# A change to a kernel

A Trainium2 kernel in raw Bass. Each change is traced through the code before it is run; then its result is given, and at the end why.

## The inputs

The reference program's inputs, by name, type and shape:

~~~text
x: float32 [32, 64, 256]
ctx_2048: float32 [32, 64, 256]
L0_attn_w_q: float32 [256, 2048]
L0_attn_b_q: float32 [2048]
L0_attn_w_k: float32 [256, 2048]
L0_attn_b_k: float32 [2048]
L0_attn_w_v: float32 [256, 2048]
L0_attn_b_v: float32 [2048]
L0_attn_w_o: float32 [2048, 256]
L0_attn_b_o: float32 [256]
L0_xattn_w: float32 [256]
L0_xattn_u: float32 [256]
L0_ffn_gate_w: float32 [16, 256]
L0_ffn_expert_up_w: float32 [16, 352, 256]
L0_ffn_expert_down_w: float32 [16, 256, 176]
L0_ffn_shared_up_w: float32 [704, 256]
L0_ffn_shared_down_w: float32 [256, 352]
L1_attn_Wq: float32 [256, 256]
L1_attn_Wk: float32 [256, 256]
L1_attn_Wv: float32 [256, 256]
L1_attn_Wout: float32 [256, 256]
L1_attn_lambda_q1: float32 [8]
L1_attn_lambda_k1: float32 [8]
L1_attn_lambda_q2: float32 [8]
L1_attn_lambda_k2: float32 [8]
L1_attn_rms_weight: float32 [16]
L1_xattn_decay: float32 []
L1_xattn_W_in: float32 [256, 256]
L1_xattn_b_in: float32 [256]
L1_xattn_W_out: float32 [256, 256]
L1_xattn_b_out: float32 [256]
L1_xattn_gamma: float32 [256]
L1_xattn_beta: float32 [256]
L1_ffn_weight: float32 [256, 256]
L1_ffn_rram_variation: float32 [256, 256]
~~~

## The kernel

This version passes the check below. Parts that the changes do not touch are left out, as marked.

~~~python
import math
import numpy as np
import concourse.bass as bass
from concourse import mybir
from contextlib import ExitStack
BATCH, SEQ, DIM = 32, 64, 256
P = 128
KC = DIM // P
TOK = 256
NBLK = BATCH * SEQ // TOK
TC = TOK // P
BB = TOK // SEQ
NEG = -1e38
H0, D0 = 16, 128
GH = 4
# ... lines 16 to 20 left out
NEXP, IEXP = 16, 176
TOPK = 4
ROWS_X = BATCH * SEQ + P
XW = DIM + 16
LAST = NBLK - 1
HALF = IEXP // 2
NCH = BATCH * SEQ // P
# ... lines 28 to 34 stand in the diff
USUB = 8
NUNIT = SUB // USUB * TC
LAMBDA_INIT = 0.8 - 0.6 * float(np.exp(-0.3 * 12))
# ... lines 38 to 42 left out
class Chain:
    def __init__(self, eng, sem, block, per_block, first=0):
        self.eng, self.sem, self.per, self.n = eng, sem, per_block, 0
# ... lines 46 to 50 left out
    def also(self, ins):
        self.n += 1
        ins.then_inc(self.sem, 1)
    def end(self):
        assert self.n == self.per, (self.n, self.per)
def wait(eng, sem, count):
    if isinstance(count, int) and count <= 0:
        return
    eng.wait_ge(sem, count)
def memory(nc, st):
    f32, f32r, bf16, i32 = mybir.dt.float32, mybir.dt.float32r, mybir.dt.bfloat16, mybir.dt.int32
    T = {}
# ... lines 63 to 86 left out
    end = place(G0, ("stat", [P, TC, 6]), ("mv", [P, TC, 2]), ("rstd", [P, TC]), ("half", [P, TC]),
# ... lines 88 to 91 left out
                ("csum", [P, NSEQ]), ("zero", [P, XW]), ("gate_w", [P, KC, NEXP]),
                ("tri16", [P, 2 * P], bf16), ("base0", [P, NEXP]), ("base", [P, NEXP]),
                ("lg", [P, TC, NEXP]), ("r2", [P, 5, TC]), ("gpad", [P, TC, 16]),
                ("grep", [P, TC, 16]), ("gtop", [P, TC, 8]), ("gsel", [P, TC, 8]),
                ("gmask", [P, TC, 4]), ("epad", [P, TC, 24]), ("erep", [P, TC, 24]),
# ... lines 97 to 103 stand in the diff
                ("sh_dn", [HALF, 2, 2, DIM]))
    end = place(up0, ("up_hi", [P, NEXP, KC, 2 * IEXP], f32r), ("up_lo", [P, NEXP, KC, 2 * IEXP], f32r),
                ("down", [HALF, NEXP, 2, DIM]))
    assert end <= Q0
    end = place(Q0, ("e_stage", [P, NSTG_E, KC * 2 * IEXP]))
    assert end <= M0
    end = place(M0, ("et_hi", [P, 2, KC * P], f32r), ("et_lo", [P, 2, KC * P], f32r),
                ("act_e", [P, 2, IEXP]), ("act_t", [HALF, 2, 2 * P]), ("y_sb", [P, NYS, DIM]),
                ("x2e", [P, 2, DIM]), ("xe", [P, NXE, XW]))
# ... lines 113 to 116 left out
    end = place(W0, ("x3", [P, 5, TC, DIM]))
    assert end <= up0
    end = place(up0, ("x4", [P, 2, TC, DIM]), ("n1", [P, TC, DIM]), ("att", [P, TC, DIM]),
                ("xt1", [P, KC, TOK]), ("att_t", [P, KC, TOK]), ("bc", [P, TC, DIM]), ("ob", [P, TC, DIM]),
# ... lines 121 to 127 stand in the diff
                ("wq_b", [P, KC, DIM]), ("wq_r", [P, KC, DIM]))
    assert end <= R0
    end = place(R0, ("gamma_r", [P, DIM]), ("beta_r", [P, DIM]), ("sum_b", [BATCH, 2, DIM]),
                ("sum_rows", [BATCH, DIM]), ("sum_c0", [P, KC, BATCH]), ("sum_c1", [P, KC, BATCH]),
                ("sum_t", [BATCH, 1]), ("rope_t", [P, 2, SEQ]), ("circ", [P, P]),
                ("bd_mask", [P, USUB]), ("rms_c", [P, 1]), ("lam", [P, 4, D1]), ("lam_s", [P, 4]),
                ("neg_lam", [P, 1]), ("half1", [P, 2 * H1]), ("nstat", [P, 5, TC, 6]),
                ("nmv", [P, 5, TC, 2]), ("nrs", [P, 5, TC]), ("nbias", [P, 5, TC]), ("zero_c", [P, TC]),
                ("rmx", [P, 2, USUB]), ("nmx", [P, 2, USUB]), ("rs", [P, 2, TC, SUB]), ("rin", [P, TC, SUB]), ("ss", [P, 2 * H1]), ("ssr", [P, 2 * H1]),
                ("keep1", [P, 2 * H1]), ("v_w", [P, KC, DIM]))
    assert end <= C0
    end = place(C0, ("ffn_w", [P, 3, KC, DIM], bf16), ("wo_w", [P, KC, DIM]))
    assert end <= G0
    T["banks"] = [st.enter_context(nc.psum_tensor(f"bank{n}", [P, 512], f32)) for n in range(8)]
# ... lines 142 to 148 stand in the diff
    mid_blk = x_mid.rearrange("(i c p) d -> i p c d", c=TC, p=P)
    csum_blk = ctx_sum.rearrange("p (i g) -> i p g", i=NBLK)
    ctx_blk = ctx_ch.rearrange("(k p) (i t) -> i p k t", p=P, t=TOK)
    GW = GH * D0
    (w_hi, w_lo, wo_hi, wo_lo, v, qk, shifted, probs, pt, at_hi, at_lo, xt_hi, xt_lo, xin, xres,
     mask16, bo_row, b_col, xn, x1, xg, xgt, terms, kch, decay, top, vch, ident, ident16) = (
        T[n] for n in """w_hi w_lo wo_hi wo_lo v qk shifted probs pt at_hi at_lo xt_hi xt_lo xin
        xres mask16 bo_row b_col xn x1 xg xgt terms kch decay top vch ident ident16""".split())
    (stat, mv, rstd, half, kstat, kmv, krstd, gstat, gmv, grstd, rowmax, rowsum, rowinv, wu, keep,
     time_w, total_w, csum, zero) = (
        T[n] for n in """stat mv rstd half kstat kmv krstd gstat gmv grstd rowmax rowsum rowinv wu
        keep time_w total_w csum zero""".split())
    (gate_w, tri16, base0, base, lg, r2, gpad, grep, gtop, gsel, gmask, epad, erep, etop, esel, cw,
     chosen, chosen16, rowid, rtop, same, slot, share, tab, tab_f, cnt_i, jcol, ids, fill_i) = (
        T[n] for n in """gate_w tri16 base0 base lg r2 gpad grep gtop gsel gmask epad erep etop esel
        cw chosen chosen16 rowid rtop same slot share tab tab_f cnt_i jcol ids fill_i""".split())
    expd = shifted
    E2V, E2, EV, E, A, A2 = range(6)
# ... lines 167 to 231 left out
    d_zero = sem("d_zero")
    d_tok = sem("d_tok")
    d_scat = sem("d_scat")
    id_set = sem("id_set")
# ... lines 236 to 249 left out
    share_ready = sem("share_ready")
# ... lines 251 to 267 left out
    def sync(sp):
# ... lines 269 to 308 left out
        sp.dma_start(xs[1 + NEXP * ROWS_X:1 + NEXP * ROWS_X + P, :], zero[:, :]).then_inc(d_zero, 16)
# ... lines 310 to 312 left out
        sp.dma_start(ctx_total.rearrange("(a b) -> a b", a=1), total_w[0:1, :]).then_inc(d_total, 16)
        def tokens_store(i):
            sp.wait_ge(g_copied, i + 1)
            sp.dma_start(xn_t[i], xgt[:, :, :].rearrange("p k t -> p (k t)")).then_inc(d_tok, 16)
# ... lines 317 to 324 left out
    def gpsimd(pool):
        pool.memset(probs[:, :, :], 0.0).then_inc(s_set, 1)
        pool.memset(half[:, :], -0.5).then_inc(s_set, 1)
        pool.memset(xg[:, :, :, :], 0.0).then_inc(s_set, 1)
# ... lines 329 to 352 left out
        def weigh(i):
# ... lines 354 to 365 left out
            pool.tensor_tensor(csum[:, :].unsqueeze(2), top[:, :, 0:1], top[:, :, 1:2], ALU.add
# ... lines 367 to 370 left out
        def scatter(b, n):
            c, k = n // TOPK, n % TOPK
            if n == 0:
                pool.wait_ge(slots_ready, b + 1)
# ... lines 375 to 383 stand in the diff
            pool.wait_ge(d_scat, 16 * (done + 1))
        def body(i, first, last):
# ... lines 386 to 606 left out
    def scalar(act):
# ... lines 608 to 700 left out
                exps(0)
        for n in range(QKV_AT[1] + 3, QKV_AT[2]):
# ... lines 703 to 713 stand in the diff
        return {"g_copy": g_copy, "g_exp": g_exp, "wkv_k": wkv_k, "wkv_exp": wkv_exp}
    def vector(dve):
        LN_STEPS, K_STEPS, SM_STEPS, WKV_STEPS = 4, 4, 2, 15
        def stats(ch, src, dst_stat, dst_mv):
            ch.also(nc.vector.bn_stats(dst_stat[:, 0, :], src[:, 0, :]))
            ch(nc.vector.bn_stats(dst_stat[:, 1, :], src[:, 1, :]))
            nc.vector.nop(nofuse=True)
            ch.also(nc.vector.bn_aggr(dst_mv[:, 0, :], dst_stat[:, 0, :]))
# ... lines 722 to 774 left out
        def attn_lo(n, g, a):
            dve.wait_ge(at_hi_done, 2 * n + a + 1)
            for e in range(GH // 2):
                h = g * GH + a * 2 + e
                ins = nc.vector.scalar_tensor_tensor(
# ... lines 780 to 892 left out
        def g_apply(b):
            dve.wait_ge(g_rs, b + 1)
            wait(dve, d_scat, 16 * TC * TOPK * (b - 1))
# ... lines 896 to 908 left out
        def g_top(b):
# ... lines 910 to 930 left out
            for c in range(TC):
                ins = nc.vector.tensor_tensor(
# ... lines 933 to 973 left out
        def g_share(b):
# ... lines 975 to 982 left out
            nc.vector.tensor_reduce(share[:, TC * b:TC * b + TC, :], same[:, :, :, :], AX.X, ALU.add
                                    ).then_inc(share_ready, 1)
            ch.end()
        def tables():
# ... lines 987 to 989 left out
            dve.wait_ge(slots_ready, NBLK)
            dve.wait_ge(share_ready, NBLK)
# ... lines 992 to 1006 left out
            nc.vector.tensor_copy(fill_i[:, :], base[:, :]).then_inc(tab_ready, 1)
# ... lines 1008 to 1098 left out
    seen = dict(d_tok=d_tok, d_mid=d_mid, d_scat=d_scat, tab_ready=tab_ready, wo_done=wo_done,
# ... lines 1100 to 1104 left out
                g_rs=g_rs, d_zero=d_zero)
    return {"sync": sync, "gpsimd": gpsimd, "tensor": tensor, "scalar": scalar, "vector": vector}, seen
def experts(nc, T, sem, A, xn_t, x_mid, xs, yt, x_sh, w_up, w_down):
    f32, f32r = mybir.dt.float32, mybir.dt.float32r
    ALU, ACT = mybir.AluOpType, mybir.ActivationFunctionType
    (sh_hi, sh_lo, sh_dn, up_hi, up_lo, down, e_stage, xe, et_hi, et_lo, act_e, act_t, y_sb, x2e, ident,
     tab, fill_i, zero) = (T[n] for n in """sh_hi sh_lo sh_dn up_hi up_lo down e_stage xe et_hi et_lo act_e act_t y_sb
     x2e ident tab fill_i zero""".split())
    bank = T["banks"]
    p_gu = bank[0:2]
    p_y, p_xt, p_at = bank[2], bank[3], bank[4]
    at_view = p_at[0:HALF, 0:2 * P]
    d_w = [sem(f"d_w{n}") for n in range(NSTG_E)]
# ... lines 1118 to 1124 stand in the diff
    et_hi_done = sem("et_hi_done")
    et_split = sem("et_split")
# ... lines 1127 to 1134 left out
    y_out = sem("y_out")
    gone = dict(d_y=d_y, d_sh=d_sh, y_out=y_out)
# ... lines 1137 to 1142 left out
    def sync(sp, tail):
        def weights(w):
            if w >= NSTG_E:
                sp.wait_ge(up_lo_done, A_PIECES + w - NSTG_E + 1)
            e = w + NEXP if w < 2 else w - 2
            sp.dma_start(e_stage[:, w % NSTG_E, :], w_up[:, e]).then_inc(d_w[w % NSTG_E], 16)
            dst = sh_dn[:, w] if w < 2 else down[:, e]
            sp.dma_start(dst, w_down[:, e]).then_inc(d_w[w % NSTG_E], 16)
        def tokens(ch):
            b, c = ch // TC, ch % TC
            sp.wait_ge(A["d_tok"], 16 * (b + 1))
            wait(sp, et_split, ch - NDE + 1)
            sp.dma_start(xe[:, ch % NXE, 0:DIM].rearrange("p (k t) -> p k t", k=KC),
                         xn_t[b].rearrange("p (k t) -> p k t", k=KC)[:, :, c * P:c * P + P]
                         ).then_inc(d_e[ch % NDE], 16)
# ... lines 1158 to 1164 stand in the diff
            sp.dma_start(xe[:, q % NXE, :], xs[bass.ds(first, P), :]).then_inc(d_e[q % NDE], 16)
        def pad(e):
            if e == 0:
                sp.wait_ge(A["tab_ready"], 3)
                sp.wait_ge(A["d_scat"], 16 * NBLK * TC * TOPK)
            first = sp.value_load(fill_i[0:1, e:e + 1], min_val=0, max_val=NEXP * ROWS_X + 1 - P)
            sp.dma_start(xs[bass.ds(first, P), :], zero[:, :]).then_inc(d_pad[e % 2], 16)
        def residual(ch):
            wait(sp, d_sh[ch % 2], 16 * (ch // 2))
            sp.wait_ge(A["d_mid"], 16 * (ch // TC + 1))
# ... lines 1175 to 1181 stand in the diff
        weights(1)
        tokens(1)
# ... lines 1184 to 1223 left out
    def tensor(pe, tail):
# ... lines 1225 to 1229 left out
        def turn(q):
            pe.wait_ge(d_e[q % NDE], 16 * (q // NDE + 1))
# ... lines 1232 to 1264 left out
        def low(s):
# ... lines 1266 to 1271 left out
            else:
                first = last = True
                pe.wait_ge(sh_ready, NCH)
                wait(pe, y_out, s - NSH)
# ... lines 1276 to 1281 left out
        for s in range(NSTEP + 2):
# ... lines 1283 to 1293 left out
            if s == 3:
                pe.wait_ge(A["k_copied"], NBLK)
# ... lines 1296 to 1305 left out
    def scalar(act, tail):
        def weights_hi(w):
            act.wait_ge(d_w[w % NSTG_E], 32 * (w // NSTG_E + 1))
            nc.scalar.activation(expert_slot(w)[0].rearrange("p k d -> p (k d)"),
                                 e_stage[:, w % NSTG_E, :], ACT.Copy).then_inc(up_hi_done, 1)
        def x_hi(q):
            if q < NCH:
                act.wait_ge(d_e[q % NDE], 16 * (q // NDE + 1))
                src = xe[:, q % NXE, 0:DIM]
                wait(act, up_done, 2 * (q - 1))
            else:
                act.wait_ge(et_done, q - NCH + 1)
                src = p_xt[:, 0:KC * P]
                act.wait_ge(up_done, 2 * min(q - 1, NCH) + max(q - 1 - NCH, 0))
# ... lines 1320 to 1352 left out
    def vector(dve, tail):
# ... lines 1354 to 1371 left out
        def take(s):
            if s < NSH:
# ... lines 1374 to 1376 left out
                nc.vector.scalar_tensor_tensor(x2e[:, ch % 2, :], p_y[:, 0:DIM], 0.5, x2e[:, ch % 2, :],
                                               ALU.mult, ALU.add).then_inc(sh_ready, 1)
# ... lines 1379 to 1386 stand in the diff
        weights_lo(1)
        tail["k_apply"](LAST, NBLK)
# ... lines 1389 to 1425 left out
    def gpsimd(pool, tail):
# ... lines 1427 to 1435 left out
                tail["scatter"](b, n)
        tail["constants"]()
# ... lines 1438 to 1448 stand in the diff
def layer1(nc, T, sem, A, E, ctx_sum, ctx_total, summary, x_sh, yt, w_in, b_in, w_out, b_out, w_qk, w_v,
# ... lines 1450 to 1463 stand in the diff
     d sq xa hi_q""".split())
    nstat, nmv, nrs, nbias, rmx, nmx, rs, rin, ss, ssr, keep1 = (
        T[n] for n in "nstat nmv nrs nbias rmx nmx rs rin ss ssr keep1".split())
    bank = T["banks"]
# ... lines 1468 to 1470 left out
    names = """d_proj d_sum proj_done rows_t cols_ready rows_ready d_bc d_out x3_ready n1_ready a_done
        a_read b_done b_read qk_ready kbd_ready s_done mx_ready p_exp e_done e_read0 e_read1 pv_done os_ready
        d_ready abs_done ss_ready ssr_ready att_ready z_norm z_sum y_norm y_sum xq_ready lnv4
        lnr4 p_chain""".split()
    S = {n: sem("z_" + n) for n in names}
    d_x3 = [sem(f"z_d_x3{n}") for n in range(2)]
    d_yg = [sem(f"z_d_yg{n}") for n in range(2)]
# ... lines 1478 to 1480 left out
    NX3 = 5
    NPROJ = 7
    UT = [(u // 4, u // 2 % 2, u % 2) for u in range(NUNIT)]
    PA, PB = {}, {}
# ... lines 1485 to 1491 left out
    def blocks(*b):
        return all(0 <= n < NBLK for n in b)
    def units(g):
        return 0 <= g < NBLK * NUNIT
    def sync_constants(sp):
        def constants(r):
            if r == 2:
                sp.wait_ge(A["d_csum"], 16 * NBLK)
                sp.wait_ge(A["d_total"], 16)
                sp.wait_ge(A["yt_done"], NBLK)
# ... lines 1502 to 1507 left out
                for n, b in enumerate((b_in, b_out)):
                    sp.dma_start(sum_b[:, n, :], b.partition_broadcast(BATCH)).then_inc(S["d_proj"], 16)
                sp.dma_start(sum_t[:, :], ctx_total.partition_broadcast(BATCH)).then_inc(S["d_proj"], 16)
# ... lines 1511 to 1523 left out
            if r == 18:
                sp.dma_start(wq_a[:, :, :], w_ffn[:, 0]).then_inc(A["d_const"], 16)
                sp.dma_start(wq_b[:, :, :], w_ffn[:, 1]).then_inc(A["d_const"], 16)
            if r == 26:
                sp.wait_ge(S["rows_ready"], 3)
                sp.dma_start(summary, sum_rows[:, :]).then_inc(S["d_sum"], 16)
        return {"constants": constants}
    def sync(sp):
        def x3_load(b):
            if b >= NX3:
                sp.wait_ge(S["b_read"], PB["wout", b - NX3] + 1)
            if b >= 2:
                sp.wait_ge(S["x3_ready"], b - 1)
# ... lines 1537 to 1543 stand in the diff
        def summary_load(b):
            wait(sp, S["z_sum"], b)
            for s in range(2):
# ... lines 1547 to 1556 stand in the diff
        summary_load(0)
        for t in range(-1, NBLK + 3):
            if blocks(t + 3):
                y_load(t + 3)
                x3_load(t + 3)
            if blocks(t - 1) and t >= 2:
                summary_load(t - 1)
            if blocks(t - 3):
                store(t - 3)
        sp.wait_ge(S["d_out"], 16 * NBLK)
    def gpsimd_constants(pool):
        def constants():
            pool.wait_ge(A["w_lo_done"], A_PIECES + NEXP + 2)
            pool.wait_ge(A["yt_done"], NBLK)
            pool.memset(half1[:, :], -0.5).then_inc(A["s_set"], 1)
            pool.memset(T["zero_c"][:, :], 0.0).then_inc(A["s_set"], 1)
# ... lines 1573 to 1575 left out
    def gpsimd(pool):
        def power(n, b):
            pool.wait_ge(VAR[n][0], VAR[n][1] + b + 1)
            ins = pool.tensor_tensor(nrs[:, n, :], nmv[:, n, :, 1], half1[:, 0:TC], ALU.pow)
# ... lines 1580 to 1598 left out
        def rms(b):
            pool.wait_ge(S["ss_ready"], b + 1)
            pool.tensor_tensor(ssr[:, :], ss[:, :], half1[:, :], ALU.pow).then_inc(S["ssr_ready"], 1)
# ... lines 1602 to 1615 left out
        pool.memset(v_bd[:, :, :, :, :, :], 0.0).then_inc(A["s_set"], 1)
# ... lines 1617 to 1655 left out
    def tensor(pe):
        def tenant(which, name, b):
            done, read, at = (("a_done", "a_read", PA[name, b]) if which == "a"
# ... lines 1659 to 1667 left out
        def t1(b):
            pe.wait_ge(S["n1_ready"], b + 1)
            done = tenant("a", "t1", b)
            turn(p_a, n1).then_inc(done, 1)
# ... lines 1672 to 1678 left out
        def qk(b, n):
            m, which = n // 2, n % 2
            done = tenant("a", f"qk{n}", b)
# ... lines 1682 to 1686 left out
            mm.then_inc(done, 1)
# ... lines 1688 to 1722 left out
        def mix(b):
            pe.wait_ge(S["d_ready"], 2 * (b + 1))
            done = tenant("b", "circ", b)
# ... lines 1726 to 1728 left out
            mm.then_inc(done, 1)
        def attn_t(b):
            pe.wait_ge(S["att_ready"], b + 1)
            done = tenant("b", "at", b)
            turn(p_b, att).then_inc(done, 1)
        def wout(b):
            pe.wait_ge(S["b_read"], PB["at", b] + 1)
            done = tenant("b", "wout", b)
# ... lines 1737 to 1741 left out
            mm.then_inc(done, 1)
        def xq_transpose(b):
            pe.wait_ge(S["xq_ready"], b + 1)
            done = tenant("b", "xqt", b)
# ... lines 1746 to 1750 left out
            mm.then_inc(done, 1)
        def ffn(b):
            pe.wait_ge(S["b_read"], PB["xqt", b] + 1)
            done = tenant("b", "ffn", b)
# ... lines 1755 to 1760 left out
            mm.then_inc(done, 1)
# ... lines 1762 to 1788 left out
    def scalar_constants(act):
        def constants(r):
            if r == 29:
                act.wait_ge(A["time_chain"], 8 + 2)
                nc.scalar.activation(lam_s[:, 2:4], lam_s[:, 0:2], ACT.Exp).then_inc(A["keep_exp"], 1)
# ... lines 1794 to 1874 left out
    def vector_constants(dve):
        chain = Chain(dve, A["time_chain"], 0, 0, 8)
        def constants(r):
# ... lines 1878 to 1888 left out
            if r == 17:
                dve.wait_ge(S["rows_t"], 1)
                nc.vector.tensor_copy(sum_cols[1][:, :, :].rearrange("p k s -> p (k s)"),
                                      p_cols[:, 0:KC * BATCH]).then_inc(S["cols_ready"], 1)
# ... lines 1893 to 1915 left out
    def vector(dve):
        ch = Chain(dve, A["sm_chain"], 0, 0, 2 * NGRP * NBLK)
        def norm_stats(n, b, src):
            ch.also(nc.vector.bn_stats(nstat[:, n, 0, :], src[:, 0, :]))
            ch(nc.vector.bn_stats(nstat[:, n, 1, :], src[:, 1, :]))
            nc.vector.nop(nofuse=True)
            ch.also(nc.vector.bn_aggr(nmv[:, n, 0, :], nstat[:, n, 0, :]))
# ... lines 1923 to 1944 stand in the diff
            norm_stats(1, b, x3[:, b % NX3])
        def rope_qk(b, n):
# ... lines 1947 to 1952 left out
            for o in range(2):
                ins = nc.vector.tensor_tensor(
                    dst[:, o], src[:, o],
                    rope_t[:, o, :].unsqueeze(1).broadcast_to([P, BB, SEQ]), ALU.mult)
# ... lines 1957 to 1964 left out
            for hf in range(2):
                for s in range(2):
# ... lines 1967 to 1970 left out
                    ins = nc.vector.tensor_tensor(o_ap, r[rows, 0, :, s, :], r[rows, 1, :, s, :], ALU.add)
# ... lines 1972 to 2048 left out
        def ffn(b):
            dve.wait_ge(S["b_done"], PB["ffn", b] + 1)
            wait(dve, S["d_out"], 16 * b)
# ... lines 2052 to 2059 stand in the diff
                g = NUNIT * t + u
                if units(g - 2) and g % 2 == 0:
                    copy_exp(g - 2)
                if u == 1 and blocks(t - 2):
                    wout(t - 2)
                if u == 3 and blocks(t - 1):
                    scale(t - 1, 1)
                if u == 7 and blocks(t - 1):
                    rms_end(t - 1)
                if u == 7 and blocks(t):
# ... lines 2070 to 2072 left out
                if 3 <= u < 7 and blocks(t + 1):
                    rope_qk(t + 1, u - 3)
                if u == 0 and blocks(t - 3):
                    x_stats(t - 3)
                if u == 1 and blocks(t - 2):
                    z_stats(t - 2)
                if u == 2 and blocks(t - 3):
                    x_apply(t - 3)
                if u == 4 and blocks(t - 1):
                    rms(t - 1)
                if u == 5 and blocks(t - 3):
                    xq_copy(t - 3)
                if u == 5 and blocks(t - 2):
# ... lines 2086 to 2094 stand in the diff
            "sync_constants": sync_constants, "gpsimd_constants": gpsimd_constants,
            "tensor_sums": tensor_sums, "scalar_constants": scalar_constants,
            "vector_constants": vector_constants}
Z_INS = ["w_in", "b_in", "w_out", "b_out", "w_qk", "w_v", "w_wo", "lambdas", "rms_col", "gamma", "beta",
         "w_ffn", "rope", "bd_mask", "circ", "mask1"]
A_INS = ["x", "ctx_ch", "w_qkv", "w_o", "b_qkv", "b_o", "wkv_wu", "ident", "mask", "decay", "gate", "tri",
         "base", "jcol", "ids", "blank"]
def lay_out(inputs):
    f = {n: np.asarray(a) for n, a in inputs.items()}
    out = {}
    def put(name, a):
        out[name] = np.ascontiguousarray(a)
    put("x", f["x"].reshape(BATCH * SEQ, DIM))
# ... lines 2108 to 2120 left out
    put("mask", np.tile(np.where(causal, 0.0, -1e10 / SCALE0), (1, TC * GH)).astype(bf16))
    put("mask1", np.tile(np.where(causal, 0.0, -1e30), (1, USUB)).astype(bf16))
    def rows(w):
        return w.reshape(KC, P, -1).transpose(1, 0, 2)
    up = f["L0_ffn_expert_up_w"]
    shared = f["L0_ffn_shared_up_w"].reshape(2, 2, IEXP, DIM).transpose(1, 0, 2, 3).reshape(2, 2 * IEXP, DIM)
    w = np.concatenate([up, shared])
    put("w_up", w.reshape(NEXP + 2, 2 * IEXP, KC, P).transpose(3, 0, 2, 1).reshape(P, NEXP + 2, -1))
    w = np.concatenate([f["L0_ffn_expert_down_w"].transpose(0, 2, 1),
                        f["L0_ffn_shared_down_w"].T.reshape(2, IEXP, DIM)])
    put("w_down", w.reshape(NEXP + 2, 2, HALF, DIM).transpose(2, 0, 1, 3))
    put("gate", rows(f["L0_ffn_gate_w"].T))
    tri = np.concatenate([np.triu(np.ones((P, P), np.float32), 1), np.ones((P, P), np.float32)], axis=1)
# ... lines 2134 to 2141 stand in the diff
    swap = np.arange(DIM) ^ 1
    qk = [f["L1_attn_Wq"], f["L1_attn_Wq"][:, swap], f["L1_attn_Wk"], f["L1_attn_Wk"][:, swap]]
    put("w_qk", np.stack([rows(a) for a in qk], axis=1))
    put("w_v", rows(f["L1_attn_Wv"]))
    put("w_wo", rows(f["L1_attn_Wout"]))
    put("lambdas", np.concatenate([f["L1_attn_lambda_" + n] for n in ("q1", "q2", "k1", "k2")]))
    put("rms_col", np.tile(f["L1_attn_rms_weight"], P // 16).reshape(P, 1))
    put("gamma", f["L1_xattn_gamma"])
    put("beta", f["L1_xattn_beta"])
    put("w_ffn", np.stack([rows(f["L1_ffn_weight"].T), rows(f["L1_ffn_rram_variation"].T)], axis=1))
    p = np.arange(P)
    freq = (1.0 / 10000.0 ** (np.arange(0, D1, 2, dtype=np.float32) / np.float32(D1))).astype(np.float32)
    ang = freq[(p % D1) // 2][:, None] * np.arange(SEQ, dtype=np.float32)
# ... lines 2155 to 2162 left out
    put("circ", np.kron(np.eye(2), circ).astype(np.float32))
    put("decay", f["L1_xattn_decay"].reshape(1))
    put("w_in", rows(f["L1_xattn_W_in"].T))
    put("b_in", f["L1_xattn_b_in"])
    put("w_out", rows(f["L1_xattn_W_out"].T))
    put("b_out", f["L1_xattn_b_out"])
    return out
def kernel(**inputs):
# ... lines 2171 to 2173 left out
    arrays = lay_out(inputs)
    ap = {n: nc.dram_tensor(n, a.shape, mybir.dt.from_np(a.dtype), kind="ExternalInput").ap()
# ... lines 2176 to 2185 stand in the diff
    out = nc.dram_tensor("out", (BATCH * SEQ, DIM), f32, kind="ExternalOutput").ap()
    with ExitStack() as st:
        T = memory(nc, st)
# ... lines 2189 to 2195 stand in the diff
        block = st.enter_context(nc.Block())
        @block.sync
# ... lines 2198 to 2223 left out
~~~

## The check

Each version is built for the chip and then run in the instruction-level simulator with its race detector on. The run must end, and the outputs must be finite and agree with the reference within bounds. A version can fail by a data race, a semaphore race, a deadlock, NaN or inf, wrong values, a read of memory that it has not written, or a refusal by the build. The simulator fills memory that was never written with NaN and refuses most reads of bytes that still belong to an earlier tile.

## Change 1, to the kernel above

~~~diff
--- before.py
+++ after.py
@@ -28,7 +28,7 @@
 NSH = 2 * NCH
 NTILE = BATCH * SEQ * TOPK // P + NEXP
 NSTEP = NSH + NTILE
-NSTG_E, NXE, NDE, NYS = 4, 10, 4, 3
+NSTG_E, NXE, NDE, NYS = 4, 10, 4, 4
 A_PIECES, A_CONST, A_SET = 16, 5, 12
 H1, D1 = 16, 8
 SUB = 2 * H1
@@ -97,7 +97,7 @@
                 ("etop", [P, TC, 8]), ("esel", [P, TC, 8]), ("cw", [P, TC, NEXP]),
                 ("chosen", [P, TC, NEXP]), ("chosen16", [P, TC, NEXP], bf16),
                 ("rowid", [P, TC, NEXP]), ("rtop", [P, TC, 8]), ("same", [P, TC, TOPK, NEXP]),
-                ("slot", [P, NCH, TOPK], i32), ("share", [P, NCH, TOPK]), ("tab", [P, 2], i32), ("ids", [P, NCH, TOPK], i32), ("fill_i", [P, NEXP], i32),
+                ("slot", [P, NCH, TOPK], i32), ("share", [P, NCH, TOPK]), ("tab", [P, 2], i32), ("ids", [P, NCH], i32), ("fill_i", [P, NEXP], i32),
                 ("tab_f", [P, 82]), ("cnt_i", [P, NEXP], i32), ("jcol", [P, 1]))
     assert end <= nc.sbuf_usable_end, (end, nc.sbuf_usable_end)
     up0 = place(W0, ("sh_hi", [P, 2, KC, 2 * IEXP], f32r), ("sh_lo", [P, 2, KC, 2 * IEXP], f32r),
@@ -121,7 +121,7 @@
                 ("rope", [P, 2, TOK]), ("zn", [P, TC, DIM]), ("hi_q", [P, TC, DIM]), ("xa", [P, TC, DIM]),
                 ("xq", [P, TC, DIM], bf16), ("xq_t", [P, KC, TOK], bf16), ("k_bd", [P, 2, USUB, SEQ]),
                 ("ex", [P, 2, USUB, SEQ]), ("et", [P, 2, 4 * P]), ("k_st", [P, 2, 4, TC, SEQ]),
-                ("yg", [P, 2, TC, TOPK, DIM]), ("v_bd", [P, 2, TC, 2, H1, 32]),
+                ("yg", [P, 2, TC, DIM]), ("v_bd", [P, 2, TC, 2, H1, 32]),
                 ("osc", [P, TC, SUB * 16]), ("d", [P, TC, DIM]), ("sq", [P, TC * DIM]))
     assert end <= Q0
     end = place(N0, ("sum_w0", [P, KC, DIM]), ("sum_w1", [P, KC, DIM]), ("wq_a", [P, KC, DIM]),
@@ -142,7 +142,7 @@
     return T
 def attention_and_wkv(nc, T, sem, x, ctx_ch, w_qkv, w_o, b_qkv, b_o, wkv_wu, ident_h, mask_h,
                       decay_h, gate_h, tri_h, base_h, jcol_h, ids_h, blank_h,
-                      x_mid, ctx_sum, ctx_total, xn_t, xs, yt):
+                      x_mid, ctx_sum, ctx_total, xn_t, xs, yt, x_sh):
     f32, f32r, bf16 = mybir.dt.float32, mybir.dt.float32r, mybir.dt.bfloat16
     ALU, ACT, AX = mybir.AluOpType, mybir.ActivationFunctionType, mybir.AxisListType
     x_blk = x.rearrange("(i c p) d -> i p c d", c=TC, p=P)
@@ -375,9 +375,14 @@
             if b == 0 and n == 0:
                 pool.wait_ge(d_gate, 16 * 6)
             done = TC * TOPK * b + n
-            pool.tensor_copy(xg[:, b % 2, c, DIM:DIM + 1].bitcast(mybir.dt.int32),
-                             ids[:, TC * b + c, k:k + 1]).then_inc(id_set, 1)
-            pool.wait_ge(id_set, done + 1)
+            if n == 0:
+                pool.wait_ge(share_ready, b + 1)
+            if k == 0:
+                pool.tensor_copy(xg[:, b % 2, c, DIM:DIM + 1].bitcast(mybir.dt.int32),
+                                 ids[:, TC * b + c:TC * b + c + 1]).then_inc(id_set, 1)
+            pool.tensor_copy(xg[:, b % 2, c, DIM + 1:DIM + 2], share[:, TC * b + c, k:k + 1]
+                             ).then_inc(id_set, 1)
+            pool.wait_ge(id_set, done + done // TOPK + 2)
             pool.indirect_dma_start(
                 out=xs, out_offset=bass.IndirectOffsetOnAxis(ap=slot[:, TC * b + c, k:k + 1], axis=0),
                 in_=xg[:, b % 2, c, :], in_offset=None).then_inc(d_scat, 16)
@@ -703,11 +708,10 @@
             weights_hi(n)
         body(0, True, False)
         act.wait_ge(d_gate, 16 * 6)
-        for n in range(TOPK):
-            act.dma_start(yt[P + n * BATCH * SEQ:P + (n + 1) * BATCH * SEQ, :]
-                          .rearrange("(p r) d -> p r d", p=P),
-                          zero[:, 0:DIM].unsqueeze(1).broadcast_to([P, BATCH * SEQ // P, DIM])
-                          ).then_inc(d_zero, 16)
+        act.dma_start(yt.rearrange("(p r) d -> p r d", p=P),
+                      zero[:, 0:DIM].unsqueeze(1).broadcast_to([P, ROWS_X // P, DIM])
+                      ).then_inc(d_zero, 16)
+        act.dma_start(x_sh[0:P, :], zero[:, 0:DIM]).then_inc(d_zero, 16)
         body(1, False, False)
         for i in range(2, NBLK):
             body(i, False, i == LAST)
@@ -1118,7 +1122,7 @@
     d_e = [sem(f"d_e{n}") for n in range(NDE)]
     d_x2e = [sem(f"d_x2e{n}") for n in range(2)]
     d_sh = [sem(f"d_sh{n}") for n in range(2)]
-    d_y = sem("d_y")
+    d_y = [sem(f"d_y{n}") for n in range(2)]
     d_pad = [sem(f"d_pad{n}") for n in range(2)]
     up_hi_done, up_lo_done = A["w_hi_done"], A["w_lo_done"]
     et_done = sem("et_done")
@@ -1158,7 +1162,7 @@
         def rows(r):
             q = NCH + r
             wait(sp, et_split, q - NDE + 1)
-            wait(sp, d_y, 16 * (r - NXE + 1))
+            wait(sp, d_y[r % 2], 16 * ((r - NXE) // 2 + 1))
             if r < NEXP:
                 sp.wait_ge(d_pad[r % 2], 16 * (r // 2 + 1))
             first = sp.value_load(tab[r:r + 1, 0:1], min_val=0, max_val=NEXP * ROWS_X + 1)
@@ -1175,7 +1179,7 @@
             sp.dma_start(x2e[:, ch % 2, :], x_mid[ch * P:ch * P + P, :]).then_inc(d_x2e[ch % 2], 16)
         def store_shared(ch):
             sp.wait_ge(sh_ready, ch + 1)
-            sp.dma_start(x_sh[ch * P:ch * P + P, :], x2e[:, ch % 2, :]).then_inc(d_sh[ch % 2], 16)
+            sp.dma_start(x_sh[P + ch * P:2 * P + ch * P, :], x2e[:, ch % 2, :]).then_inc(d_sh[ch % 2], 16)
         sp.wait_ge(A["wo_done"], 2 * NGRP * NBLK)
         tokens(0)
         weights(0)
@@ -1379,8 +1383,10 @@
             else:
                 r = s - NSH
                 dve.wait_ge(low_done, s + 1)
-                wait(dve, d_y, 16 * (r - NYS + 1))
-                nc.vector.tensor_copy(y_sb[:, r % NYS, :], p_y[:, 0:DIM]).then_inc(y_out, 1)
+                wait(dve, d_y[r % 2], 16 * ((r - NYS) // 2 + 1))
+                nc.vector.tensor_scalar(y_sb[:, r % NYS, :], p_y[:, 0:DIM],
+                                        xe[:, (NCH + r) % NXE, DIM + 1:DIM + 2], None, ALU.mult
+                                        ).then_inc(y_out, 1)
         tail["k_stats"](LAST)
         weights_lo(0)
         x_lo(0)
@@ -1438,11 +1444,15 @@
         def store(r):
             pool.wait_ge(y_out, r + 1)
             if r == 0:
-                pool.wait_ge(A["d_zero"], 16 * (1 + TOPK))
+                pool.wait_ge(A["d_zero"], 16 * 3)
+                for n in range(2):
+                    pool.wait_ge(d_sh[n], 16 * (NCH // 2))
+            wait(pool, d_y[r % 2], 16 * (r // 2))
             pool.indirect_dma_start(
-                out=yt, out_offset=bass.IndirectOffsetOnAxis(ap=xe[:, (NCH + r) % NXE, DIM:DIM + 1].bitcast(mybir.dt.int32), axis=0),
-                in_=y_sb[:, r % NYS, :], in_offset=None).then_inc(d_y, 16)
-            pool.wait_ge(d_y, 16 * (r + 1))
+                out=(x_sh, yt)[r % 2],
+                out_offset=bass.IndirectOffsetOnAxis(
+                    ap=xe[:, (NCH + r) % NXE, DIM:DIM + 1].bitcast(mybir.dt.int32), axis=0),
+                in_=y_sb[:, r % NYS, :], in_offset=None, compute_op=ALU.add).then_inc(d_y[r % 2], 16)
         for r in range(NTILE):
             store(r)
     return {"sync": sync, "gpsimd": gpsimd, "tensor": tensor, "scalar": scalar, "vector": vector}, gone
@@ -1450,14 +1460,14 @@
            w_wo, lambdas, rms_col, gamma, beta, w_ffn, rope_h, bd_mask_h, circ_h, mask_h, out):
     f32, bf16 = mybir.dt.float32, mybir.dt.bfloat16
     ALU, ACT, AX = mybir.AluOpType, mybir.ActivationFunctionType, mybir.AxisListType
-    sh_blk = x_sh.rearrange("(i c p) d -> i p c d", c=TC, p=P)
+    sh_blk = x_sh[P:, :].rearrange("(i c p) d -> i p c d", c=TC, p=P)
     out_blk = out.rearrange("(i c p) d -> i p c d", c=TC, p=P)
-    yt_blk = yt[P:, :].rearrange("(i c p k) d -> i p c k d", c=TC, p=P, k=TOPK)
+    yt_blk = yt[P:, :].rearrange("(i c p) d -> i p c d", c=TC, p=P)
     sum_blk = summary.rearrange("(i c s) d -> i s c d", c=TC, s=2)
     (qk_w, v_w, wo_w, ffn_w, ident, ident16, mask1, rope_t, bd_mask, circ, gamma_r, beta_r, lam, lam_s,
-     neg_lam, rms_c, half1, sum_b, sum_t, sum_rows, wq_a, wq_b, wq_r, share) = (
+     neg_lam, rms_c, half1, sum_b, sum_t, sum_rows, wq_a, wq_b, wq_r) = (
         T[n] for n in """qk_w v_w wo_w ffn_w ident ident16 mask1 rope_t bd_mask circ gamma_r beta_r lam
-        lam_s neg_lam rms_c half1 sum_b sum_t sum_rows wq_a wq_b wq_r share""".split())
+        lam_s neg_lam rms_c half1 sum_b sum_t sum_rows wq_a wq_b wq_r""".split())
     sum_w, sum_cols = (T["sum_w0"], T["sum_w1"]), (T["sum_c0"], T["sum_c1"])
     (x3, x4, n1, att, xt1, att_t, bc, ob, rope, zn, xq, xq_t, k_bd, ex, et, k_st, yg, q_bd, v_bd, osc, d,
      sq, xa, hi_q) = (T[n] for n in """x3 x4 n1 att xt1 att_t bc ob rope zn xq xq_t k_bd ex et k_st yg q_bd v_bd osc
@@ -1537,7 +1547,7 @@
             sp.dma_start(x3[:, b % NX3, :, :], sh_blk[b]).then_inc(d_x3[b % 2], 16)
         def y_load(b):
             wait(sp, S["x3_ready"], b - 1)
-            sp.dma_start(yg[:, b % 2, :, :, :], yt_blk[b]).then_inc(d_yg[b % 2], 16)
+            sp.dma_start(yg[:, b % 2, :, :], yt_blk[b]).then_inc(d_yg[b % 2], 16)
         def store(b):
             sp.wait_ge(S["b_read"], PB["ffn", b] + 1)
             sp.dma_start(out_blk[b], ob[:, :, :]).then_inc(S["d_out"], 16)
@@ -1547,10 +1557,9 @@
                 sp.dma_start(bc[SEQ * s:SEQ * s + SEQ, :, :],
                              sum_blk[b][s].partition_broadcast(SEQ)).then_inc(S["d_bc"], 16)
         for n in range(2):
-            sp.wait_ge(E["d_sh"][n], 16 * (NCH // 2))
+            sp.wait_ge(E["d_y"][n], 16 * (NTILE // 2))
         x3_load(0)
         x3_load(1)
-        sp.wait_ge(E["d_y"], 16 * NTILE)
         y_load(0)
         y_load(1)
         sp.wait_ge(S["d_sum"], 16)
@@ -1923,22 +1932,11 @@
             ch(nc.vector.bn_aggr(nmv[:, n, 1, :], nstat[:, n, 1, :]))
             nc.vector.tensor_scalar(nmv[:, n, :, 1], nmv[:, n, :, 1], LN_EPS, None, ALU.add
                                     ).then_inc(VAR[n][0], 1)
-        def comb(b, k):
-            if k == 0:
-                dve.wait_ge(d_x3[b % 2], 16 * (b // 2 + 1))
-                dve.wait_ge(d_yg[b % 2], 16 * (b // 2 + 1))
-                if b == 0:
-                    dve.wait_ge(A["share_ready"], NBLK)
-            for c in range(TC):
-                ins = nc.vector.scalar_tensor_tensor(
-                    x3[:, b % NX3, c, :], yg[:, b % 2, c, k, :], share[:, TC * b + c, k:k + 1],
-                    x3[:, b % NX3, c, :], ALU.mult, ALU.add)
-                if c == 0:
-                    ch.also(ins)
-                elif k < TOPK - 1:
-                    ch(ins)
-            if k == TOPK - 1:
-                ins.then_inc(S["x3_ready"], 1)
+        def comb(b):
+            dve.wait_ge(d_x3[b % 2], 16 * (b // 2 + 1))
+            dve.wait_ge(d_yg[b % 2], 16 * (b // 2 + 1))
+            nc.vector.tensor_tensor(x3[:, b % NX3, :, :], x3[:, b % NX3, :, :], yg[:, b % 2, :, :], ALU.add
+                                    ).then_inc(S["x3_ready"], 1)
         def norm1(b):
             dve.wait_ge(S["x3_ready"], b + 1)
             wait(dve, S["n1_ready"], b)
@@ -2052,8 +2050,7 @@
             nc.vector.tensor_tensor(ob[:, :, :], p_b[:, :].rearrange("p (c d) -> p c d", c=TC),
                                     x4[:, b % 2, :, :], ALU.add).then_inc(S["b_read"], 1)
         dve.wait_ge(A["s_set"], A_SET + 3)
-        for k in range(TOPK):
-            comb(0, k)
+        comb(0)
         norm1(0)
         for t in range(-1, NBLK + 3):
             for u in range(NUNIT):
@@ -2086,9 +2083,8 @@
                     y_stats(t - 2)
                 if u == 6 and blocks(t - 3):
                     ffn(t - 3)
-                if u < 3 and blocks(t + 2):
-                    for k in ((0, 1), (2,), (3,))[u]:
-                        comb(t + 2, k)
+                if u == 2 and blocks(t + 2):
+                    comb(t + 2)
                 if u == 6 and blocks(t + 2):
                     norm1(t + 2)
     return {"sync": sync, "gpsimd": gpsimd, "tensor": tensor, "scalar": scalar, "vector": vector,
@@ -2134,8 +2130,7 @@
     put("tri", tri.astype(bf16))
     put("base", np.tile((np.arange(NEXP) * ROWS_X + 1).astype(np.float32), (P, 1)))
     put("jcol", np.arange(P, dtype=np.float32).reshape(P, 1))
-    n = np.arange(BATCH * SEQ * TOPK, dtype=np.int32) + P
-    put("ids", n.reshape(NCH, P, TOPK).transpose(1, 0, 2))
+    put("ids", (np.arange(BATCH * SEQ, dtype=np.int32) + P).reshape(NCH, P).T)
     blank = np.zeros((P, XW), np.int32)
     blank[:, DIM] = np.arange(P)
     put("blank", blank.view(np.float32))
@@ -2176,10 +2171,10 @@
           for n, a in arrays.items()}
     f32 = mybir.dt.float32
     x_mid = nc.dram_tensor("x_mid", (BATCH * SEQ, DIM), f32).ap()
-    x_sh = nc.dram_tensor("x_sh", (BATCH * SEQ, DIM), f32).ap()
+    x_sh = nc.dram_tensor("x_sh", (ROWS_X, DIM), f32).ap()
     xn_t = nc.dram_tensor("xn_t", (NBLK, P, KC * TOK), f32).ap()
     xs = nc.dram_tensor("xs", (1 + NEXP * ROWS_X + P, XW), f32).ap()
-    yt = nc.dram_tensor("yt", (P + BATCH * SEQ * TOPK, DIM), f32).ap()
+    yt = nc.dram_tensor("yt", (ROWS_X, DIM), f32).ap()
     summary = nc.dram_tensor("summary", (BATCH, DIM), f32).ap()
     ctx_sum = nc.dram_tensor("ctx_sum", (P, KC * BATCH), f32).ap()
     ctx_total = nc.dram_tensor("ctx_total", (1,), f32).ap()
@@ -2189,7 +2184,7 @@
         def sem(name):
             return st.enter_context(nc.semaphore(name))
         attend, a = attention_and_wkv(nc, T, sem, *[ap[n] for n in A_INS], x_mid, ctx_sum, ctx_total,
-                                      xn_t, xs, yt)
+                                      xn_t, xs, yt, x_sh)
         moe, e = experts(nc, T, sem, a, xn_t, x_mid, xs, yt, x_sh, ap["w_up"], ap["w_down"])
         last = layer1(nc, T, sem, a, e, ctx_sum, ctx_total, summary, x_sh, yt,
                       *[ap[n] for n in Z_INS], out)
~~~

### Trace

1. The hunks in order.
- NYS goes from 3 to 4, so `y_sb` grows by 1024 B per partition; `x2e` and `xe` move up by 1024 B.
- `ids` becomes [P, NCH] and `yg` becomes [P, 2, TC, DIM]. Buffers placed after each move down.
- `attention_and_wkv` takes `x_sh`.
- `scatter` waits on `share_ready`, copies ids once per (b, c) and a share per k into column DIM+1 of `xg`, with a new `id_set` count.
- ACT zeroes `yt` in one DMA and `x_sh[0:P]` in another, both on `d_zero`.
- `d_y` becomes two semaphores; `rows`, `take` and `store` follow.
- `store_shared` and `sh_blk` shift by P rows.
- `take` scales by column DIM+1 of `xe`.
- `store` accumulates into `x_sh` (even r) or `yt` (odd r).
- `yt_blk`, `y_load`, the start of layer 1's `sync`, `comb` and its calls shrink.
- The host's `ids`, the DRAM shapes and the call change.

2. Constants. NCH = 2048/128 = 16, NSH = 32, NTILE = 8192/128 + 16 = 80, ROWS_X = 2176. Token ids run from 128 to 2175, so they fit `x_sh` and `yt` of 2176 rows. Host `ids` is `reshape(NCH, P).T`, [128, 16], which matches the tile. Its load stands in omitted lines, so the rank of that index cannot be read.

3. `id_set` count. At b=0, n=0 there are two copies and the wait is 0+0+2 = 2. At n=3 the copies are 4 shares and 1 id, and the wait is 3+0+2 = 5. At n=4 they are 5+2 = 7, and the wait is 4+1+2 = 7. At the last, done=127: 128+32 = 160, and the wait is 127+31+2 = 160. Each wait equals the total issued so far, so none can be met early.

4. Can the share copy overwrite a row that the previous scatter still reads? `scatter` still ends with `pool.wait_ge(d_scat, 16 * (done + 1))`, so scatter n has landed before copy n+1. The row is XW = 272 wide, so column 257 exists, and `pool.memset(xg...)` covered it. Both copies are SBUF to SBUF on matching partitions, legal for GpSimd.

5. Who writes `share` before the Pool reads it? `tensor_reduce(share[:, TC*b:TC*b+TC, :]...).then_inc(share_ready, 1)` writes it once per block, and `pool.wait_ge(share_ready, b + 1)` at n == 0 orders it.
Does the new wait close a cycle? DVE would have to hold `g_share(b)` behind something that needs scatter b, or that the Pool issues behind that wait. `g_apply(b)` waits `16 * TC * TOPK * (b - 1)`, the scatters through block b-2. Through that wait, a cycle needs `g_share(b)` after `g_apply(b+2)`. `cw`, `chosen` and `same` have no block index, which argues for g_share close behind g_top. The call order is omitted; no printed line forms the cycle.

6. Zeroing. `yt` as (p r) is 128 × 17 rows, and the source broadcast is [P, 17, 256]. `d_zero` gets the xs tail (16) plus two ACT DMAs, 48, which equals `16 * 3`. Because 48 is the whole total, the wait cannot pass on partial increments. ACT waits for `d_gate` before reading `zero`.

7. Are indices unique within one accumulate? The Trainium skill's page on DMA says a repeated row keeps one addend. A tile holds rows of one expert, so each token appears at most once. Padding rows come from `zero`, with ids 0..127 from `blank[:, DIM] = np.arange(P)`, distinct from each other and below P. Their share column is 0 and their x is 0, so they add zero to the dump rows.

8. Can two accumulates on one tensor overlap? That page also warns that a write landing between an accumulate's read and its write is lost. `wait(pool, d_y[r % 2], 16 * (r // 2))`: r=0 and 1 pass; r=2 needs `d_y[0]` at 16, which is store 0; r=3 needs `d_y[1]` at 16; r=79 needs 624 = 39·16, all earlier odd stores. Stores r and r+1 in flight have different tensors. Before the first, the Pool waits for `d_zero` and for both `d_sh` at 128, eight stores each; so the shared rows have landed.

9. `y_sb` reuse. r=4 waits `d_y[0]` ≥ 16·(0//2+1) = 16, store 0; r=5 waits `d_y[1]` ≥ 16, store 1; r=3 gives (-1)//2+1 = 0, no wait. r=79 gives 75//2+1 = 38, and store 75 is the 38th odd one. With NYS even the parity of r and r-4 agrees. The same holds for `rows` with NXE = 10: r=10 waits store 0, r=79 waits 16·35 for store 69. Each `d_y` has one increment outstanding at most, so no wait can be met by another store.

10. New operand of `take`. `xe[:, (NCH+r) % NXE, 257]` is written by the `rows` DMA of XW columns. PE's `turn` waits `d_e`, and DVE waits `low_done, s + 1`, whose matmul follows the transpose of that tile. The order carries through. One PSUM tensor input with an fp32 SBUF pointer scalar is legal on VectorE. The slot is refilled only after store r, which follows `y_out`.

11. The removed wait after each store: does anything rely on it? After store 79 two DMAs may still read `y_sb` and `xe`. The Pool goes on to `memset(v_bd)`. By size from `up0`, yg now spans 43008 to 47104 and v_bd 47104 to 63488, inside `up_lo` (45056 to 90112), not at M0. Last readers of `up_lo` are PE's matmuls, and `y_out` ≥ 80 stands behind them. Are there other Pool memsets in layer 1? DVE waits `A_SET + 3`, and half1, zero_c and q_bd make exactly three; v_bd is one more. The rest of layer 1's data flow starts from `x3`, loaded after the wait of 16·40 on both `d_y`.

12. Could `rows(10)`, which waits on `d_y[0]`, precede `store_shared(15)`, now a condition of store 0? `rows(10)` also waits `et_split` ≥ 23, in the tile steps, after PE's `wait_ge(sh_ready, NCH)`. The order of sync's issue is omitted; nothing printed shows the inversion.

13. `comb`. x3 and yg are both [P, TC, DIM]; waits on `d_x3` and `d_yg` precede, and `x3_ready` rises once per block as before. `y_load(b)` waits `x3_ready` ≥ b-1, which frees slot b-2. The removed `share_ready` wait belonged to the removed read. `Chain` counts its own increments, and per is 0, so fewer of them keep its count consistent. Block t+2 is combined at u=2 before `norm1` at u=6.

14. Space. The M0 group grows from 23552 to 24576 B. Its limit stands in omitted lines, so the total cannot be compared.

15. Weighing. Every printed path closes: sums are regrouped but the same, and ordering holds. The riskiest access is the accumulate into `x_sh` and `yt`; it is closed by `wait(pool, d_y[r % 2], 16 * (r // 2))` together with the `d_zero` and `d_sh` waits. Residual risk lies in the unseen placement of `g_share`, sync's issue order and the M0 limit. A pass is forecast.

Verdict before the run: it passes the check (chance of passing: 80 in 100).

### Result

The version passed the check. It also gave the right result on a Trainium2 chip.

## Why change 1 passed

A near version failed with a semaphore race:

~~~text
SemaphoreRace: Pool (I-2937) waits for semaphore $188 d_y >= 16, which can be met by Pool (I-2931) (incremented it to 16) and also by Pool (I-2935) (incremented it to 32): on hardware the wait may pass after either.
~~~

From that version to this one (the hunks that bear on the fault; 14 others are left out):

~~~diff
--- before.py
+++ after.py
@@ -29,5 +29,5 @@
 NTILE = BATCH * SEQ * TOPK // P + NEXP
 NSTEP = NSH + NTILE
-NSTG_E, NXE, NDE, NYS = 4, 10, 4, 3
+NSTG_E, NXE, NDE, NYS = 4, 10, 4, 4
 A_PIECES, A_CONST, A_SET = 16, 5, 12
 H1, D1 = 16, 8
@@ -1119,5 +1123,5 @@
     d_x2e = [sem(f"d_x2e{n}") for n in range(2)]
     d_sh = [sem(f"d_sh{n}") for n in range(2)]
-    d_y = sem("d_y")
+    d_y = [sem(f"d_y{n}") for n in range(2)]
     d_pad = [sem(f"d_pad{n}") for n in range(2)]
     up_hi_done, up_lo_done = A["w_hi_done"], A["w_lo_done"]
@@ -1159,5 +1163,5 @@
             q = NCH + r
             wait(sp, et_split, q - NDE + 1)
-            wait(sp, d_y, 16 * (r - NXE + 1))
+            wait(sp, d_y[r % 2], 16 * ((r - NXE) // 2 + 1))
             if r < NEXP:
                 sp.wait_ge(d_pad[r % 2], 16 * (r // 2 + 1))
@@ -1380,6 +1384,8 @@
                 r = s - NSH
                 dve.wait_ge(low_done, s + 1)
-                wait(dve, d_y, 16 * (r - NYS + 1))
-                nc.vector.tensor_copy(y_sb[:, r % NYS, :], p_y[:, 0:DIM]).then_inc(y_out, 1)
+                wait(dve, d_y[r % 2], 16 * ((r - NYS) // 2 + 1))
+                nc.vector.tensor_scalar(y_sb[:, r % NYS, :], p_y[:, 0:DIM],
+                                        xe[:, (NCH + r) % NXE, DIM + 1:DIM + 2], None, ALU.mult
+                                        ).then_inc(y_out, 1)
         tail["k_stats"](LAST)
         weights_lo(0)
@@ -1439,9 +1445,13 @@
             pool.wait_ge(y_out, r + 1)
             if r == 0:
-                pool.wait_ge(A["d_zero"], 16 * (1 + TOPK))
+                pool.wait_ge(A["d_zero"], 16 * 3)
+                for n in range(2):
+                    pool.wait_ge(d_sh[n], 16 * (NCH // 2))
+            wait(pool, d_y[r % 2], 16 * (r // 2))
             pool.indirect_dma_start(
-                out=yt, out_offset=bass.IndirectOffsetOnAxis(ap=xe[:, (NCH + r) % NXE, DIM:DIM + 1].bitcast(mybir.dt.int32), axis=0),
-                in_=y_sb[:, r % NYS, :], in_offset=None).then_inc(d_y, 16)
-            wait(pool, d_y, 16 * r)
+                out=(x_sh, yt)[r % 2],
+                out_offset=bass.IndirectOffsetOnAxis(
+                    ap=xe[:, (NCH + r) % NXE, DIM:DIM + 1].bitcast(mybir.dt.int32), axis=0),
+                in_=y_sb[:, r % NYS, :], in_offset=None, compute_op=ALU.add).then_inc(d_y[r % 2], 16)
         for r in range(NTILE):
             store(r)
@@ -1548,8 +1558,7 @@
                              sum_blk[b][s].partition_broadcast(SEQ)).then_inc(S["d_bc"], 16)
         for n in range(2):
-            sp.wait_ge(E["d_sh"][n], 16 * (NCH // 2))
+            sp.wait_ge(E["d_y"][n], 16 * (NTILE // 2))
         x3_load(0)
         x3_load(1)
-        sp.wait_ge(E["d_y"], 16 * NTILE)
         y_load(0)
         y_load(1)
~~~

The easiest place to break was `store`. The passing kernel kept one scatter in flight: `pool.wait_ge(d_y, 16 * (r + 1))` followed each one.

The near version waited `wait(pool, d_y, 16 * r)` instead. After store 1 that is `d_y >= 16` with stores 0 and 1 both outstanding on one semaphore. The message says the wait "can be met by" I-2931 "and also by" I-2935; the only instructions shown that raise `d_y` are the scatters of `store`, so these are stores 0 and 1, with I-2937 the wait after store 1. The rule stands in the message and in the Trainium skill's page on DMA: two DMAs in flight on one semaphore can fill each other's count, so a value short of their full total does not prove that the earlier one has landed.

This version also keeps two scatters in flight, but on separate counters: `d_y = [sem(f"d_y{n}") for n in range(2)]`. `wait(pool, d_y[r % 2], 16 * (r // 2))` demands every earlier increment of that counter before issuing the next, so one is outstanding per counter. `NYS` = 4 and `NXE` = 10 are even, so the waits in `take` and `rows` name the counter that store r-4 or r-10 raised.

The same line orders accumulates: even r adds into `x_sh`, odd r into `yt`, so the two in flight never share a tensor. The `d_zero` and `d_sh` waits put the initial contents there first.

The trace in hindsight. The forecast was right. Steps 8 and 9 decided it: one increment outstanding per `d_y`, and accumulates in flight on different tensors. Step 3 has one false number: with `NBLK` = 8 and `TC * TOPK` = 8 the last scatter has done = 63, not 127, so 64 + 16 = 80 copies stand against a wait of 63 + 15 + 2 = 80; its conclusion holds. Steps 5 and 12 rested on left-out call orders, step 2 on the unseen load of `ids`, step 7 on the unseen table and load of `blank`, step 11 partly on the unseen memsets, and step 14 on the unseen limit. The pass settles, for the simulator's run, the doubts over `g_share`, the issue order of sync and the space; the chip gave the right result too.

To carry over. When a change lets two DMAs fly where each used to be awaited, check that every increment a wait on their semaphore does not count is ordered after that wait or after the increments it counts, and that every wait on it for a slot's reuse names the semaphore that the slot's earlier DMA raised (here, with `r % 2` in the wait, an even slot count). For accumulating DMAs, check also that the two in flight write different bytes.
